# A change to a kernel

A Trainium2 kernel in raw Bass. Each change is traced through the code before it is run; then its result is given, and at the end why.

## The inputs

From the reference program:

~~~python
kernel_name = 'mk_xattn_ffn_d1_seqx_r8_f1d4cc'
~~~

The reference program's inputs, by name, type and shape:

~~~text
x: float32 [16, 64, 512]
ctx_4096: float32 [16, 64, 512]
fside_Bx32xSxS2_0: float32 [16, 32, 64, 64]
mask_BxSxS2_bk0: bool [16, 64, 64]
L0_xattn_Wq: float32 [512, 4096]
L0_xattn_Wk: float32 [512, 4096]
L0_xattn_Wv: float32 [512, 4096]
L0_xattn_Wo: float32 [4096, 512]
L0_ffn_base_W: float32 [512, 512]
L0_ffn_base_b: float32 [512]
L0_ffn_router_W: float32 [15, 512]
L0_ffn_router_b: float32 [15]
L0_ffn_A: float32 [8, 16, 512]
L0_ffn_B: float32 [8, 512, 16]
L0_ffn_expert_map: int32 [15]
~~~

## The kernel

This version passes the check below. Parts that the changes do not touch are left out, as marked.

~~~python
from contextlib import ExitStack
import concourse.bass as bass
from concourse import mybir
F32 = mybir.dt.float32
F32R = mybir.dt.float32r
U32 = mybir.dt.uint32
U8 = mybir.dt.uint8
I32 = mybir.dt.int32
ALU = mybir.AluOpType
ACT = mybir.ActivationFunctionType
AX = mybir.AxisListType
P = 128
B, S, D, H, DH = 16, 64, 512, 32, 128
T = B * S
NT = T // P
DC = D // P
HALF = T // 2
# ... lines 18 to 28 left out
TW = {2: 1, 3: 0, 4: 2, 6: 3}
RAW = {0: (0, 0), 1: (1, 0), 5: (1, 1)}
NV, NK, NQ = 16, 16, 16
NBLK = NV + NK + NQ
NSET = 4 + NK + NQ
QA = NV + NK
def wset(n):
# ... lines 36 to 50 stand in the diff
RB = 11
BASE = 16512
def xattn_ffn(nc, x, ctx_in, bias_in, mask_in, Wq, Wk, Wv, Wo, base_W, base_b, router_W, router_b,
# ... lines 54 to 68 left out
    with ExitStack() as stack:
        def at(name, offset, shape, dt=F32):
            return nc.alloc_sbuf_tensor_at(name, shape, dt, offset=BASE + offset)
        def bank(name):
            return stack.enter_context(nc.psum_tensor(name, [P, 512], F32))
        def sem(name):
            return stack.enter_context(nc.semaphore(name))
        R0 = 0
        co_hi = at("co_hi", R0, [P, 7, 2, HALF], F32R)
        co_lo = at("co_lo", R0 + 28672, [P, 7, 2, HALF], F32R)
# ... lines 79 to 100 left out
        wv_hi = at("wv_hi", R1, [P, 7, 2, HALF], F32R)
        wv_lo = at("wv_lo", R1 + 28672, [P, 7, 2, HALF], F32R)
# ... lines 103 to 114 left out
        ctx = at("ctx", R3, [P, NT, D])
        y = at("y", R3, [P, NT, D])
        R4 = 145408
        wv_raw = at("wv_raw", R4, [P, DC, 2 * HALF])
        madd = at("madd", R4, [P, NB, S])
        bias = [at(f"bias{i}", R4 + 2048 * (1 + i), [P, NB, S]) for i in range(2)]
        sc = at("sc", R4 + 6144, [P, NB, S])
        pr = [at(f"pr{i}", R4 + 8192 + 2048 * i, [P, NB, S]) for i in range(2)]
        pT = at("pT", R4 + 12288, [P, NT, S])
        wk_raw = [at(f"wk_raw{i}", R4 + 16384 + 4096 * i, [P, DC, 2 * DH]) for i in range(2)]
# ... lines 125 to 130 stand in the diff
        twv = at("twv", R5, [P, 4, 2, HALF])
        twk = at("twk", R5, [P, 4, 2, DH])
        xn = at("xn", R5 + 4096, [P, NX, D])
# ... lines 134 to 141 left out
        hwT_lo = at("hwT_lo", R6 + 1024, [P, 2, P], F32R)
        xn2 = at("xn2", R6 + 8192, [P, NX, D])
        R7 = R6 + 16384
# ... lines 145 to 150 stand in the diff
        some = at("some", r7, [P, NB])
        mx = at("mx", r7 + 32, [P, NB])
        sm = at("sm", r7 + 64, [P, NB])
# ... lines 154 to 161 left out
        pP = [bank("pP0"), bank("pP1")]
        pY = [bank("pY0"), bank("pY1")]
        pS = bank("pS")
        pT_ = bank("pT_")
# ... lines 166 to 175 left out
        def first_turn(j):
            return (pS, pO[0])[j % 2]
        def second_turn(j):
            return (pT_, pO[1])[j % 2]
        ld_ctx = [sem(f"ld_ctx{i}") for i in range(NT)]
        ld_x = [sem(f"ld_x{i}") for i in range(NT)]
        ld_v0 = [[sem(f"ld_v0_{r}{c}") for c in range(2)] for r in range(2)]
        ld_wv = sem("ld_wv")
        ld_wk = [sem("ld_wk0"), sem("ld_wk1")]
        ld_wo, ld_k, ld_v = sem("ld_wo"), sem("ld_k"), sem("ld_v")
        ld_bias = [sem("ld_bias0"), sem("ld_bias1")]
        ld_mask, ld_small, ld_ffn = sem("ld_mask"), sem("ld_small"), sem("ld_ffn")
        put = [[sem(f"put{i}_{n}") for n in range(4)] for i in range(2)]
        stored = sem("stored")
        made0, made, mask_made, msk, sel_made = sem("made0"), sem("made"), sem("mask_made"), sem("msk"), sem("sel_made")
        warmed = sem("warmed")
        ln_step, ve_made, rstd_made, xn_made = sem("ln_step"), sem("ve_made"), sem("rstd_made"), sem("xn_made")
        shift_made, xn2_made = sem("shift_made"), sem("xn2_made")
        turned, turned_hi, turned_lo = sem("turned"), sem("turned_hi"), sem("turned_lo")
# ... lines 195 to 201 stand in the diff
        c1_made, u_made, v_made = sem("c1_made"), sem("u_made"), sem("v_made")
        c11_made, c12_made, c21_made, c22_made = sem("c11_made"), sem("c12_made"), sem("c21_made"), sem("c22_made")
        wo_h, wo_l = sem("wo_h"), sem("wo_l")
        bias_made, s_full, s_read = sem("bias_made"), sem("s_full"), sem("s_read")
        sm_step, sub_made, exp_made, p_made = sem("sm_step"), sem("sub_made"), sem("exp_made"), sem("p_made")
        t_full, t_made = sem("t_full"), sem("t_made")
        o_full, o_hi, o_lo = sem("o_full"), sem("o_hi"), sem("o_lo")
        y_full, y_added = sem("y_full"), sem("y_added")
        fw_full, fw_hi, fw_lo = sem("fw_full"), sem("fw_hi"), sem("fw_lo")
        g_full, r_step, lg_made, ex_made, hw_made = (sem("g_full"), sem("r_step"), sem("lg_made"),
                                                     sem("ex_made"), sem("hw_made"))
        hwT_full, hwT_h, hwT_l = sem("hwT_full"), sem("hwT_h"), sem("hwT_l")
        yb_made, f_full, out_made = sem("yb_made"), sem("f_full"), sem("out_made")
# ... lines 215 to 228 left out
        def raw_block(w, r, c):
            raw, width = raw_of(w)
            return raw[:, 2 * r:2 * r + 2, c * width:(c + 1) * width]
        def tw_of(w):
            return twv if w < 4 else twk
        def w_source(w, slot):
            return tw_of(w)[:, TW[slot], :, :] if slot in TW else raw_block(w, *RAW[slot])
        def w_part(w, part):
            return ((wv_hi, wv_lo) if w < 4 else (wk_hi, wk_lo))[part]
        def a_part(j, part):
            return ((co_hi, co_lo) if j < 4 else (xo_hi, xo_lo))[part]
        def tile_cols(j):
            return slice(j % 4 * P, (j % 4 + 1) * P)
        def piece(n, i):
            if n < QA:
                return stage[n % 2][i][:, :]
            return q[:, i % 2, i // 2 * HALF:(i // 2 + 1) * HALF]
# ... lines 246 to 251 left out
        def wait_raw(eng, w, *blocks):
            if w == 0:
                for r, c in blocks:
                    eng.wait_ge(ld_v0[r][c], 16)
            elif w < 4:
                eng.wait_ge(ld_wv, 16 * w)
            else:
                eng.wait_ge(ld_wk[w % 2], 16 * ((w - 4) // 2 + 1))
# ... lines 260 to 270 left out
        def _(sp):
# ... lines 272 to 274 left out
            def load_ctx(t):
                sp.dma_start(ctx[:, t, :], ctx_d[:, t, :]).then_inc(ld_ctx[t], 16)
# ... lines 277 to 287 left out
            def load_bias(h):
                for f in range(2):
                    for i in range(2):
                        sp.dma_start(bias[h % 2][64 * f:64 * f + 64, i::2, :], bias_d[f, i, h]
                                     ).then_inc(ld_bias[h % 2], 16)
            def load_wo(i):
                sp.dma_start(wo_raw[:, :, :], wo_d[:, 2 * i:2 * i + 2, :]).then_inc(ld_wo, 16)
            def load_k(i):
                sp.dma_start(k[:, :, :], k_hbm[2 * i:2 * i + 2].rearrange("h p t -> p h t")).then_inc(ld_k, 16)
# ... lines 297 to 299 left out
            def store(n, i, made_):
                sp.wait_ge(made_, n + 1)
# ... lines 302 to 305 left out
                sp.dma_start(dst, stage[n % 2][i][:, :]).then_inc(put[n % 2][i], 16)
            load_ctx(0)
            load_wv0(0, 0)
            load_ctx(1)
# ... lines 310 to 317 stand in the diff
            for n in range(QA + 1):
                if n == QA:
                    for i in range(4):
                        sp.wait_ge(put[0][i], 16 * QA // 2)
# ... lines 322 to 328 left out
                if 0 < n:
                    store(n - 1, 2, c21_made)
                if n < QA:
                    store(n, 3, c22_made)
                if n in (0, 4, 8):
# ... lines 334 to 352 stand in the diff
            load_wk(22)
            sp.wait_ge(prod, DONE[QA - 1, 4])
            sp.dma_start(bb[:, :], base_b.partition_broadcast(P)).then_inc(ld_small, 16)
            sp.dma_start(rb[:, :], router_b.partition_broadcast(P)).then_inc(ld_small, 16)
            sp.dma_start(mapi[:, :], emap.partition_broadcast(P)).then_inc(ld_small, 16)
            for i in range(NP):
                if i + 23 < NSET:
                    load_wk(i + 23)
                if i + 1 < NP:
                    sp.wait_ge(s_read, 2 * i + 1)
                    load_bias(2 * i + 2)
                    sp.wait_ge(s_full, 2 * i + 2)
                    load_k(i + 1)
                    sp.wait_ge(s_read, 2 * i + 2)
                    load_bias(2 * i + 3)
                    sp.wait_ge(wo_l, i + 1)
                    load_wo(i + 1)
# ... lines 370 to 376 stand in the diff
                    for o in range(DC):
                        sp.dma_start(b_raw[:, o, :].rearrange("p (e r) -> p e r", e=E), b_d[:, o]
                                     ).then_inc(ld_ffn, 16)
            for t in range(NT):
                sp.wait_ge(out_made, t + 1)
                sp.dma_start(out_d[:, t, :], y[:, t, :]).then_inc(stored, 16)
            sp.wait_ge(stored, 16 * NT)
        @block.gpsimd
        def _(pool):
# ... lines 386 to 395 left out
            def sums_of_b(w):
# ... lines 397 to 402 left out
                nc.gpsimd.tensor_tensor(tw[:, 0, :, :], raw_block(w, 1, 1), raw_block(w, 0, 1), ALU.subtract
                                        ).then_inc(tw_made, 1)
                pool.wait_ge(w_lo[2], w)
                pool.wait_ge(tw_made, 4 * w + 1)
                nc.gpsimd.tensor_tensor(tw[:, 1, :, :], tw[:, 0, :, :], raw_block(w, 0, 0), ALU.add
                                        ).then_inc(tw_made, 1)
                pool.wait_ge(w_lo[4], w)
                nc.gpsimd.tensor_tensor(tw[:, 2, :, :], raw_block(w, 0, 1), raw_block(w, 0, 0), ALU.subtract
                                        ).then_inc(tw_made, 1)
                pool.wait_ge(w_lo[6], w)
                pool.wait_ge(tw_made, 4 * w + 2)
                nc.gpsimd.tensor_tensor(tw[:, 3, :, :], raw_block(w, 1, 0), tw[:, 1, :, :], ALU.subtract
                                        ).then_inc(tw_made, 1)
            def add_mask(h):
# ... lines 417 to 437 stand in the diff
                if n >= NV - 1:
                    sums_of_b(wset(n + 1))
                if 16 <= n < 28 and n % 3 == 1:
# ... lines 441 to 445 left out
            def lower_wo(i):
                pool.wait_ge(wo_h, i + 1)
                hi, lo = wo[i % 2]
# ... lines 449 to 458 left out
            for t in range(NT):
                b = t % NX
                if t >= NX:
                    pool.wait_ge(xn2_made, t - NX + 1)
# ... lines 463 to 466 left out
            for t in range(NT):
                pool.wait_ge(xn2_made, t + 1)
                nc.gpsimd.tensor_tensor(y[:, t, :], y[:, t, :], bb[:, :], ALU.add).then_inc(yb_made, 1)
        @block.scalar
        def _(act):
            act.wait_ge(made0, 2)
# ... lines 473 to 479 stand in the diff
                act.wait_ge(prod, DONE[n, 6])
                if n >= 2:
                    act.wait_ge(c21_made, n - 1)
                nc.scalar.copy(u_s[n % 2][:, :], x_bank(n)[:, :]).then_inc(u_made, 1)
            def copy_v(n):
                act.wait_ge(prod, DONE[n, 5])
                if n >= 1:
                    act.wait_ge(c22_made, n)
                nc.scalar.copy(v_s[:, :], x_bank(n)[:, :]).then_inc(v_made, 1)
            def copy_c12(n):
                act.wait_ge(prod, DONE[n, 3])
                wait_piece(act, n, 1)
                nc.scalar.copy(piece(n, 1), x_bank(n)[:, :]).then_inc(c12_made, 1)
# ... lines 493 to 501 stand in the diff
                nc.scalar.copy(w_part(w, 0)[:, slot, :, :], w_source(w, slot)).then_inc(w_hi[slot], 1)
            def first_high(j):
# ... lines 504 to 540 stand in the diff
                    higher(w, 1)
                    copy_u(n)
                    higher(w, 2)
# ... lines 544 to 550 stand in the diff
                    higher(late, 6)
                    copy_c12(n)
                    higher(w, 5)
                    higher(w, 6)
                    break
                if w is not None:
                    higher(w, 1)
                if late is not None:
# ... lines 559 to 572 stand in the diff
                act.wait_ge(sub_made, h + 1)
                nc.scalar.activation(pr[h % 2][:, :, :], sc[:, :, :], ACT.Exp).then_inc(exp_made, 1)
            def turned_p(h):
                act.wait_ge(t_full, h + 1)
                nc.scalar.copy(pT[:, :, :], pT_[:, :].rearrange("p (j q) -> p j q", q=64)).then_inc(t_made, 1)
            def o_high(h):
                i, s = h // 2, h % 2
                for n in range(2):
                    act.wait_ge(o_full, 2 * h + n + 1)
                    if s == 0 and n == 0 and i >= 2:
                        act.wait_ge(y_full, NT * (i - 1))
                    nc.scalar.copy(of_parity(oT[i % 2][0], s, n), pO[n][:, :].rearrange("p (t q) -> p t q", q=S)
                                   ).then_inc(o_hi, 1)
            def wo_high(i):
                act.wait_ge(ld_wo, 16 * (i + 1))
                if i >= 2:
                    act.wait_ge(y_full, NT * (i - 1))
                nc.scalar.copy(wo[i % 2][0][:, :, :], wo_raw[:, :, :]).then_inc(wo_h, 1)
            def split_ffn(n):
# ... lines 592 to 595 left out
                else:
                    nc.scalar.copy(dst, src).then_inc(fw_hi, 1)
            for i in range(NP - 1):
# ... lines 599 to 604 stand in the diff
                if w is not None:
                    higher(w, 1)
                exp(2 * i + 1)
                turned_p(2 * i)
# ... lines 609 to 636 left out
            for n in range(DC, NFW):
                split_ffn(n)
            for i in range(NT + 1):
                if i < NT:
# ... lines 641 to 652 stand in the diff
                act.wait_ge(lg_made, n + 1)
                tiles = slice(n * NRB, (n + 1) * NRB)
                nc.scalar.activation(ex[:, tiles, :], lg[:, tiles, :], ACT.Exp).then_inc(ex_made, 1)
            for t in range(NT):
                act.wait_ge(hwT_full, t + 1)
                nc.scalar.copy(hwT_hi[:, t % 2, :], pTurn[t % 2][:, 0:P]).then_inc(hwT_h, 1)
        @block.vector
        def _(dve):
            def lower(dst, src, hi, done):
                nc.vector.tensor_tensor(dst, src, hi.bitcast(F32), ALU.subtract).then_inc(done, 1)
            def lower_w(w, slot):
                dve.wait_ge(w_hi[slot], w + 1)
# ... lines 665 to 676 stand in the diff
                dve.wait_ge(prod, DONE[n, 4])
                wait_piece(dve, n, 2)
                nc.vector.tensor_tensor(piece(n, 2), y_bank(n)[:, :], u_s[n % 2][:, :], ALU.add).then_inc(c21_made, 1)
            def first_low(j):
                cols = tile_cols(j)
# ... lines 682 to 710 stand in the diff
            def aggregate(n):
                nc.vector.bn_aggr(mv[:, n % NX, :], st[:, n % NX, :]).then_inc(ln_step, 1)
            def plus_eps(n):
                b = n % NX
# ... lines 715 to 731 left out
                    plus_eps(m)
            def normalise(n):
                for m, t in ((2 * n, n), (2 * n + 1, n + 4)):
# ... lines 735 to 762 stand in the diff
                    lower_w(w, 0)
                    make_c11(n)
                    lower_w(w, 1)
                    lower_w(w, 2)
# ... lines 767 to 774 left out
                    lower_w(w, 6)
                    break
                if w is not None:
# ... lines 778 to 787 stand in the diff
                    sums_of_a(j)
                if w is not None:
                    lower_w(w, 2)
# ... lines 791 to 797 stand in the diff
                    dve.wait_ge(ld_mask, 64)
                    nc.vector.tensor_scalar(madd[:, :, :], mask8[:, :, :], -NEG, NEG, ALU.mult, ALU.add
                                            ).then_inc(mask_made, 1)
# ... lines 801 to 805 left out
            def split_ffn(n):
                dve.wait_ge(fw_hi, n + 1)
                dst, src = ffn_weight(n, 1)
                hi, _ = ffn_weight(n, 0)
# ... lines 810 to 821 left out
            def scores(h):
                dve.wait_ge(s_full, h + 1)
                dve.wait_ge(bias_made, h + 1)
                nc.vector.scalar_tensor_tensor(out=sc[:, :, :], in0=pS[:, :].rearrange("p (b k) -> p b k", k=S),
                                               scalar=SCALE, in1=bias[h % 2][:, :, :], op0=ALU.mult,
                                               op1=ALU.add).then_inc(s_read, 1)
                dve.wait_ge(s_read, h + 1)
                nc.vector.tensor_reduce(mx[:, :], sc[:, :, :], AX.X, ALU.max).then_inc(sm_step, 1)
                dve.wait_ge(sm_step, 4 * h + 1)
                nc.vector.tensor_tensor(sc[:, :, :], sc[:, :, :],
                                        mx[:, :].unsqueeze(2).to_broadcast([P, NB, S]),
                                        ALU.subtract).then_inc(sub_made, 1)
# ... lines 834 to 849 left out
            for i in range(NP - 1):
                n = QA + 1 + i
                w = next_set(n)
                h = 2 * i
# ... lines 854 to 863 stand in the diff
                if w is not None:
                    lower_w(w, 1)
# ... lines 866 to 959 left out
            for i in range(NT + 3):
# ... lines 961 to 969 left out
                if i >= 3:
                    t = i - 3
                    dve.wait_ge(turned_hi, t + 1)
                    cols = slice(t * P, (t + 1) * P)
# ... lines 974 to 987 left out
        def _(pe):
            def product(bank_, pairs, first=True, last=True, read_between=False):
                terms = [(a[i], b[j]) for a, b in pairs for i, j in ((0, 0), (1, 0), (0, 1))]
                for n, (a, b) in enumerate(terms):
# ... lines 992 to 1014 stand in the diff
                             for c in range(2)]
                dst = (x_bank if p in (1, 6, 5, 3) else y_bank)(n)
                product(dst[:, :], pairs, first=p in (1, 2, 7), last=p in (2, 3, 4), read_between=True).then_inc(prod, 1)
            def turn(src, dst):
                for c in range(DC):
                    mm = nc.tensor.transpose(dst[:, c * P:(c + 1) * P], src[:, c * P:(c + 1) * P], ident[:, :])
                mm.then_inc(turned, 1)
            def turn_ctx(t, dst):
# ... lines 1023 to 1029 stand in the diff
                else:
                    m = 2 * (j - 4)
                    pe.wait_ge(xn_made, m + 2)
                    turn(xn[:, m % NX, :], first_turn(j))
                    turn(xn[:, (m + 1) % NX, :], second_turn(j))
            def warm_up(count):
# ... lines 1036 to 1054 stand in the diff
            for n in range(2, QA):
                times(n, 1)
                times(n - 1, 3)
                times(n, 2)
# ... lines 1059 to 1064 stand in the diff
            for p in (1, 2, 6, 7, 5):
                times(QA, p)
            times(QA - 1, 3)
# ... lines 1068 to 1071 left out
            def scores(h):
                if h % 2 == 0:
                    pe.wait_ge(ld_k, 16 * (h // 2 + 1))
                    pe.wait_ge(c11_made, QA + h // 2 + 1)
                else:
                    pe.wait_ge(c12_made, QA + h // 2 + 1)
# ... lines 1078 to 1088 left out
            def turn_p(h):
                pe.wait_ge(p_made, h + 1)
                if h >= 1:
                    pe.wait_ge(t_made, h)
                for j in range(NB // 2):
                    mm = nc.tensor.transpose(pT_[:, j * P:(j + 1) * P],
                                             pr[h % 2][:, 2 * j:2 * j + 2, :].rearrange("p a k -> p (a k)"), ident[:, :])
                mm.then_inc(t_full, 1)
            def times_v(h):
                if h % 2 == 0:
                    pe.wait_ge(ld_v, 16 * (h // 2 + 1))
                pe.wait_ge(t_made, h + 1)
                if h >= 1:
                    pe.wait_ge(o_lo, 2 * h)
                s = h % 2
                for t in range(NT):
                    for d in range(2):
                        for i in range(2):
                            rows = slice(64 * i, 64 * i + 64)
                            mm = nc.tensor.matmul(pO[i][64 * d:64 * d + 64, t * S:(t + 1) * S],
                                                  v[rows, t, s * DH + 64 * d:s * DH + 64 * d + 64],
                                                  pT[rows, t, :], start=True, stop=True)
                            if t == NT - 1 and d == 1:
                                mm.then_inc(o_full, 1)
            def times_wo(pair, t, heads=(0, 1)):
# ... lines 1114 to 1122 left out
                cols = slice(t * P, (t + 1) * P)
# ... lines 1124 to 1128 left out
            def ffn_weights(n):
# ... lines 1130 to 1149 left out
                else:
                    for o in range(DC):
                        mm = nc.tensor.transpose(dst[:, o * P:(o + 1) * P], b_raw[:, o, :], ident[:, :])
                mm.then_inc(fw_full, 1)
# ... lines 1154 to 1159 stand in the diff
                scores(h + 1)
                times(n, 2)
                times_wo(i - 1, 1)
# ... lines 1163 to 1203 left out
            def xt_parts(t):
                cols = slice(t * P, (t + 1) * P)
# ... lines 1206 to 1214 left out
            def base(t):
# ... lines 1216 to 1219 left out
                product(pF[t % 4][:, :], [(xt, (fw[0][:, c, :], fw[1][:, c, :])) for c, xt in enumerate(xt_parts(t))],
                        last=False)
# ... lines 1222 to 1226 left out
            def lora(t):
                pe.wait_ge(hwT_l, t + 1)
                product(pF[t % 4][:, :], [((hwT_hi[:, t % 2, :], hwT_lo[:, t % 2, :]), (bt[0][:, :], bt[1][:, :]))],
                        first=False).then_inc(f_full, 1)
# ... lines 1231 to 1277 left out
~~~

## The check

Each version is built for the chip and then run in the instruction-level simulator with its race detector on. The run must end, and the outputs must be finite and agree with the reference within bounds. A version can fail by a data race, a semaphore race, a deadlock, NaN or inf, wrong values, a read of memory that it has not written, or a refusal by the build. The simulator fills memory that was never written with NaN and refuses most reads of bytes that still belong to an earlier tile. The race detector takes semaphore waits and drains, with what follows from them, as order. Queue order serves between TensorE's matmuls and transposes, except in the row-tile case below; on another engine it does not order a compute instruction's write after an earlier compute instruction's read, whatever the distance. It also counts as data races, when nothing orders them, two engines on one PSUM bank and 32-partition quadrant, reads included; two matmuls from different row tiles of one tiling mode into one bank and quadrant; and two Pool instructions in which different Q7 cores both read or both write the same 16 partitions, the cores being counted from each operand's start partition. A wait on an engine's compute instruction covers its earlier compute instructions. Most reads of SBUF or PSUM bytes last written under another tensor's name are refused, padding included.

## Change 1, to the kernel above

~~~diff
--- before.py
+++ after.py
@@ -36,15 +36,19 @@
     return n // 4 if n < NV else n - 12
 def last_of(w):
     return 4 * w + 3 if w < 4 else w + 12
-ORDER = [(0, 1), (1, 1), (0, 2), (1, 2), (0, 6), (0, 7), (0, 5), (0, 3), (0, 4), (1, 6), (1, 7), (1, 5)]
-for n_ in range(2, QA):
+ORDER = [(1, 1), (0, 2), (1, 2), (0, 4), (0, 3), (0, 7), (1, 6), (1, 7), (1, 5), (2, 1), (1, 3), (2, 2), (1, 4),
+         (2, 6), (2, 7), (2, 5)]
+for n_ in range(3, QA):
     ORDER += [(n_, 1), (n_ - 1, 3), (n_, 2), (n_ - 1, 4), (n_, 6), (n_, 7), (n_, 5)]
 ORDER += [(QA, p) for p in (1, 2, 6, 7, 5)] + [(QA - 1, 3), (QA - 1, 4), (QA, 3), (QA, 4)]
 for n_ in range(QA + 1, NBLK):
     ORDER += [(n_, p) for p in (1, 2, 6, 7, 5, 3, 4)]
 DONE = {step: i + 1 for i, step in enumerate(ORDER)}
-FIRST_TURN = [0, 1] + list(range(4, 16, 2))
-SECOND_TURN = [2, 3] + list(range(5, 17, 2))
+FIRST_TURN = [0, 1, 4, 6, 10, 12, 14, 16]
+SECOND_TURN = [2, 3, 5, 7, 11, 13, 15, 17]
+AGAIN = (8, 9)
+NTURN = 18
+SUM_ORDER = [1, 2, 3, 0, 4, 5, 6, 7]
 NFW = DC + DC // 2 + 1
 NX = 4
 NRB = NT // 2
@@ -125,6 +129,7 @@
         a_raw = at("a_raw", R4 + 16384, [P, D])
         r_raw = at("r_raw", R4 + 18432, [NR, D])
         b_raw = at("b_raw", R4 + 20480, [P, DC, ER])
+        b12 = [at("b12_hi", R4 + 16384, [P, 2, HALF], F32R), at("b12_lo", R4 + 20480, [P, 2, HALF], F32R)]
         low = [at("low_c", R2, [P, DC, P]), at("low_x", R4 + 6144, [P, DC, P])]
         sums_a = [at("sums_c", R2 + 2048, [P, 4, 2, P]), at("sums_x", R4 + 8192, [P, 4, 2, P])]
         R5 = R4 + 24576
@@ -145,6 +150,7 @@
         c1_s = at("c1_s", R7, [P, HALF])
         u_s = [at("u_s0", R7 + 2048, [P, HALF]), at("u_s1", R7 + 7168 + 416, [P, HALF])]
         v_s = at("v_s", R7 + 4096, [P, HALF])
+        a21 = [at("a21_hi", R7 + 7168 + 416, [P, 2, P], F32R), at("a21_lo", R7 + 7168 + 1440, [P, 2, P], F32R)]
         ident = at("ident", R7 + 6144, [P, P])
         mask8 = at("mask8", R7 + 6656, [P, NB, S], U8)
         r7 = R7 + 7168
@@ -195,7 +201,8 @@
         low_made, sum_step = sem("low_made"), sem("sum_step")
         a01_hi, a01_lo, a6_hi, a6_lo = sem("a01_hi"), sem("a01_lo"), sem("a6_hi"), sem("a6_lo")
         as_hi, as_lo = sem("as_hi"), sem("as_lo")
-        tw_made, t3_half, t1_first = sem("tw_made"), sem("t3_half"), sem("t1_first")
+        tw_made = sem("tw_made")
+        b12_h, b12_l, a21_h, a21_l = sem("b12_h"), sem("b12_l"), sem("a21_h"), sem("a21_l")
         w_hi = [sem(f"w_hi{i}") for i in range(7)]
         w_lo = [sem(f"w_lo{i}") for i in range(7)]
         prod = sem("prod")
@@ -310,8 +317,8 @@
             load_wv0(1, 0)
             load_ctx(4)
             load_wv0(0, 1)
+            load_ctx(5)
             load_wv0(1, 1)
-            load_ctx(5)
             for t in (2, 3):
                 load_ctx(t)
                 load_ctx(t + 4)
@@ -334,19 +341,20 @@
                     load_wv(n // 4 + 1)
                 if n == 6:
                     for t in range(NT):
-                        sp.wait_ge(turned, 8)
+                        sp.wait_ge(turned, 10)
                         sp.dma_start(y[:, t, :], x_d[:, t, :]).then_inc(ld_x[t], 16)
                 if n == 7:
                     for f in range(2):
                         for i in range(2):
                             sp.dma_start(mask8[64 * f:64 * f + 64, i::2, :], mask_d[f, i]).then_inc(ld_mask, 16)
                 if n in (9, 10):
+                    sp.wait_ge(prod, DONE[0, 7])
                     load_wk(n - 5)
-                if n == 30:
+                if n == 20:
+                    load_wo(0)
+                if n in (28, 29):
                     sp.wait_ge(as_lo, 8)
-                    load_bias(0)
-                    load_bias(1)
-                    load_wo(0)
+                    load_bias(n - 28)
             for i in range(4):
                 sp.wait_ge(put[1][i], 16 * QA // 2)
             load_v(0)
@@ -370,7 +378,7 @@
                     sp.wait_ge(o_full, 4 * (i + 1))
                     load_v(i + 1)
                 if i == NP - 2:
-                    sp.wait_ge(prod, 7 * NBLK)
+                    sp.wait_ge(prod, len(ORDER))
                     sp.dma_start(bw_raw[:, :, :], bw_d).then_inc(ld_ffn, 16)
                     sp.dma_start(a_raw[:, :], a_d).then_inc(ld_ffn, 16)
                     sp.dma_start(r_raw[:, :], router_W).then_inc(ld_ffn, 16)
@@ -417,21 +425,6 @@
                 pool.wait_ge(ld_bias[h % 2], 64 * (h // 2 + 1))
                 b = bias[h % 2]
                 nc.gpsimd.tensor_tensor(b[:, :, :], b[:, :, :], madd[:, :, :], ALU.add).then_inc(bias_made, 1)
-            def lower_w(w, slot):
-                pool.wait_ge(w_hi[slot], w + 1)
-                nc.gpsimd.tensor_tensor(w_part(w, 1)[:, slot, :, :], w_source(w, slot),
-                                        w_part(w, 0)[:, slot, :, :].bitcast(F32), ALU.subtract).then_inc(w_lo[slot], 1)
-            wait_raw(pool, 0, (0, 0), (0, 1), (1, 1))
-            nc.gpsimd.tensor_tensor(twv[:, 0, 1, :], wv_raw[:, 3, HALF:], wv_raw[:, 1, HALF:], ALU.subtract
-                                    ).then_inc(t3_half, 1)
-            nc.gpsimd.tensor_tensor(twv[:, 2, :, :], raw_block(0, 0, 1), raw_block(0, 0, 0), ALU.subtract
-                                    ).then_inc(t1_first, 1)
-            lower_w(0, 3)
-            pool.wait_ge(tw_made, 2)
-            wait_raw(pool, 0, (1, 0))
-            nc.gpsimd.tensor_tensor(twv[:, 3, :, :], raw_block(0, 1, 0), twv[:, 1, :, :], ALU.subtract
-                                    ).then_inc(tw_made, 2)
-            lower_w(0, 6)
             for n in range(QA + 1):
                 if n in (1, 5, 9):
                     sums_of_b(n // 4 + 1)
@@ -473,7 +466,7 @@
             nc.scalar.activation(warm[:, :], mhalf[:, :], ACT.Exp).then_inc(warmed, 1)
             def copy_p1(n):
                 act.wait_ge(prod, DONE[n, 1])
-                if n >= 1:
+                if n >= 2:
                     act.wait_ge(c11_made, n)
                 nc.scalar.copy(c1_s[:, :], x_bank(n)[:, :]).then_inc(c1_made, 1)
             def copy_u(n):
@@ -493,9 +486,7 @@
             def higher(w, slot):
                 if w >= 1 and w != 4:
                     act.wait_ge(prod, DONE[last_of(w - 1), PROD[slot]])
-                if w == 0 and slot == 4:
-                    act.wait_ge(t1_first, 1)
-                elif slot in TW:
+                if slot in TW:
                     act.wait_ge(tw_made, 4 * w + 1 + TW[slot])
                 else:
                     wait_raw(act, w, RAW[slot])
@@ -504,37 +495,49 @@
                 act.wait_ge(turned, FIRST_TURN[j] + 1)
                 nc.scalar.copy(a_part(j, 0)[:, 0:2, :, tile_cols(j)],
                                first_turn(j)[:, :].rearrange("p (k c t) -> p k c t", k=2, c=2)).then_inc(a01_hi, 1)
-            def second_rows(j):
+            def rows_out(j):
+                act.wait_ge(turned, AGAIN[1] + 1 if j == 0 else SECOND_TURN[j] + 1)
+                if j != 1:
+                    act.wait_ge(sum_step, 4 * SUM_ORDER.index(j))
+                nc.scalar.copy(low[j // 4][:, :, :], second_turn(j)[:, :].rearrange("p (c t) -> p c t", c=DC)
+                               ).then_inc(low_made, 1)
+            def last_high(j):
                 cols = tile_cols(j)
                 act.wait_ge(turned, SECOND_TURN[j] + 1)
-                if j >= 1:
-                    act.wait_ge(sum_step, 4 * j)
-                nc.scalar.copy(low[j // 4][:, :, :], second_turn(j)[:, :].rearrange("p (c t) -> p c t", c=DC)
-                               ).then_inc(low_made, 1)
                 nc.scalar.copy(a_part(j, 0)[:, 6, :, cols],
                                second_turn(j)[:, 2 * P:4 * P].rearrange("p (c t) -> p c t", c=2)).then_inc(a6_hi, 1)
             def sums_high(j):
-                act.wait_ge(sum_step, 4 * (j + 1))
+                act.wait_ge(sum_step, 4 * (SUM_ORDER.index(j) + 1))
                 nc.scalar.copy(a_part(j, 0)[:, 2:6, :, tile_cols(j)], sums_a[j // 4][:, :, :, :]).then_inc(as_hi, 1)
+            def piece_of_first(i, p, bank_, made_):
+                act.wait_ge(prod, DONE[0, p])
+                nc.scalar.copy(piece(0, i), bank_[:, :]).then_inc(made_, 1)
             first_high(0)
             higher(0, 0)
             first_high(1)
             higher(0, 1)
-            second_rows(0)
-            copy_p1(0)
-            sums_high(0)
+            last_high(0)
+            act.wait_ge(turned, SECOND_TURN[0] + 1)
+            nc.scalar.copy(a21[0][:, :, :], second_turn(0)[:, 0:2 * P].rearrange("p (c t) -> p c t", c=2)
+                           ).then_inc(a21_h, 1)
+            wait_raw(act, 0, (0, 1))
+            nc.scalar.copy(b12[0][:, :, :], raw_block(0, 0, 1)).then_inc(b12_h, 1)
+            rows_out(1)
+            last_high(1)
+            higher(0, 5)
+            piece_of_first(0, 2, pP[0], c11_made)
+            copy_p1(1)
+            sums_high(1)
             higher(0, 3)
             higher(0, 2)
+            piece_of_first(2, 4, pP[1], c21_made)
+            piece_of_first(1, 3, pP[0], c12_made)
+            piece_of_first(3, 7, pP[1], c22_made)
             higher(0, 4)
-            second_rows(1)
-            copy_u(0)
-            higher(0, 5)
-            sums_high(1)
-            copy_v(0)
-            higher(0, 6)
             for n in range(1, QA + 1):
                 w, late, j = next_set(n), late_set(n), prep_at(n)
-                copy_p1(n)
+                if n > 1:
+                    copy_p1(n)
                 if w is not None:
                     higher(w, 0)
                 if n == QA:
@@ -544,7 +547,8 @@
                     higher(w, 3)
                     copy_v(n)
                     higher(w, 4)
-                copy_c12(n - 1)
+                if n > 1:
+                    copy_c12(n - 1)
                 if late is not None:
                     higher(late, 5)
                 if n == QA:
@@ -559,14 +563,21 @@
                     higher(late, 6)
                 if j is not None:
                     first_high(j)
-                    second_rows(j)
+                    rows_out(j)
+                    last_high(j)
                 copy_u(n)
                 if w is not None:
                     higher(w, 2)
                     higher(w, 3)
                 if j is not None:
                     sums_high(j)
+                if n == 1:
+                    higher(0, 6)
+                if n == 2:
+                    rows_out(0)
                 copy_v(n)
+                if n == 2:
+                    sums_high(0)
                 if w is not None:
                     higher(w, 4)
             def exp(h):
@@ -599,6 +610,25 @@
                 n = QA + 1 + i
                 w = next_set(n)
                 copy_p1(n)
+                if i == 0:
+                    higher(w, 0)
+                    exp(0)
+                    higher(w, 1)
+                    copy_u(n)
+                    higher(w, 2)
+                    higher(w, 3)
+                    turned_p(0)
+                    exp(1)
+                    copy_v(n)
+                    higher(w, 4)
+                    o_high(0)
+                    wo_high(0)
+                    turned_p(1)
+                    copy_c12(n)
+                    higher(w, 5)
+                    o_high(1)
+                    higher(w, 6)
+                    continue
                 if w is not None:
                     higher(w, 0)
                 exp(2 * i)
@@ -641,12 +671,12 @@
                     b = i % NX
                     act.wait_ge(shift_made, i + 1)
                     if i >= NX:
-                        act.wait_ge(turned, 2 * NT + i - NX + 1)
+                        act.wait_ge(turned, NTURN + i - NX + 1)
                     nc.scalar.activation(xn2[:, b, :], y[:, i, :], ACT.Identity, scale=rstd[:, b:b + 1],
                                          bias=shift[:, b:b + 1]).then_inc(xn2_made, 1)
                 if i >= 1:
                     t = i - 1
-                    act.wait_ge(turned, 2 * NT + t + 1)
+                    act.wait_ge(turned, NTURN + t + 1)
                     nc.scalar.copy(xT_hi[:, :, t * P:(t + 1) * P],
                                    pTurn[t % 2][:, :].rearrange("p (c t) -> p c t", c=DC)).then_inc(turned_hi, 1)
             for n in range(NT // NRB):
@@ -665,12 +695,12 @@
                 lower(w_part(w, 1)[:, slot, :, :], w_source(w, slot), w_part(w, 0)[:, slot, :, :], w_lo[slot])
             def make_c11(n):
                 dve.wait_ge(prod, DONE[n, 2])
-                dve.wait_ge(c1_made, n + 1)
+                dve.wait_ge(c1_made, n)
                 wait_piece(dve, n, 0)
                 nc.vector.tensor_tensor(piece(n, 0), y_bank(n)[:, :], c1_s[:, :], ALU.add).then_inc(c11_made, 1)
             def make_c22(n):
                 dve.wait_ge(prod, DONE[n, 7])
-                dve.wait_ge(v_made, n + 1)
+                dve.wait_ge(v_made, n)
                 wait_piece(dve, n, 3)
                 nc.vector.tensor_tensor(piece(n, 3), y_bank(n)[:, :], v_s[:, :], ALU.add).then_inc(c22_made, 1)
             def make_c21(n):
@@ -682,29 +712,33 @@
                 dve.wait_ge(a01_hi, j + 1)
                 lower(a_part(j, 1)[:, 0:2, :, cols], first_turn(j)[:, :].rearrange("p (k c t) -> p k c t", k=2, c=2),
                       a_part(j, 0)[:, 0:2, :, cols], a01_lo)
+            def last_low(j):
+                cols = tile_cols(j)
+                dve.wait_ge(a6_hi, j + 1)
+                lower(a_part(j, 1)[:, 6, :, cols], second_turn(j)[:, 2 * P:4 * P].rearrange("p (c t) -> p c t", c=2),
+                      a_part(j, 0)[:, 6, :, cols], a6_lo)
             def sums_of_a(j):
-                cols, low_, s = tile_cols(j), low[j // 4], sums_a[j // 4]
+                low_, s, k = low[j // 4], sums_a[j // 4], SUM_ORDER.index(j)
                 one = first_turn(j)[:, :].rearrange("p (k c t) -> p k c t", k=2, c=2)
-                two_ = second_turn(j)[:, 2 * P:4 * P].rearrange("p (c t) -> p c t", c=2)
-                dve.wait_ge(low_made, j + 1)
-                if j >= 1:
-                    dve.wait_ge(as_lo, j)
+                dve.wait_ge(low_made, k + 1)
+                if k >= 1:
+                    dve.wait_ge(as_lo, k)
                 nc.vector.tensor_tensor(s[:, 2, :, :], low_[:, 0:2, :], low_[:, 2:4, :], ALU.add).then_inc(sum_step, 1)
                 if j >= 2:
                     first_low(j)
-                dve.wait_ge(sum_step, 4 * j + 1)
+                dve.wait_ge(sum_step, 4 * k + 1)
                 nc.vector.tensor_tensor(s[:, 0, :, :], s[:, 2, :, :], one[:, 0, :, :], ALU.subtract
                                         ).then_inc(sum_step, 1)
                 nc.vector.tensor_tensor(s[:, 1, :, :], one[:, 0, :, :], low_[:, 0:2, :], ALU.subtract
                                         ).then_inc(sum_step, 1)
-                dve.wait_ge(sum_step, 4 * j + 2)
+                dve.wait_ge(sum_step, 4 * k + 2)
                 nc.vector.tensor_tensor(s[:, 3, :, :], one[:, 1, :, :], s[:, 0, :, :], ALU.subtract
                                         ).then_inc(sum_step, 1)
-                dve.wait_ge(a6_hi, j + 1)
-                lower(a_part(j, 1)[:, 6, :, cols], two_, a_part(j, 0)[:, 6, :, cols], a6_lo)
+                if j >= 1:
+                    last_low(j)
             def sums_low(j):
                 cols = tile_cols(j)
-                dve.wait_ge(as_hi, j + 1)
+                dve.wait_ge(as_hi, SUM_ORDER.index(j) + 1)
                 lower(a_part(j, 1)[:, 2:6, :, cols], sums_a[j // 4][:, :, :, :], a_part(j, 0)[:, 2:6, :, cols], as_lo)
             def sums(n, t):
                 nc.vector.bn_stats(st[:, n % NX, :], y[:, t, :]).then_inc(ln_step, 1)
@@ -735,28 +769,46 @@
                     b = m % NX
                     dve.wait_ge(rstd_made, m + 1)
                     if m >= NX:
-                        dve.wait_ge(turned, 8 + m - NX + 1)
+                        dve.wait_ge(turned, 10 + m - NX + 1)
                     nc.vector.tensor_scalar(xn[:, b, :], y[:, t, :], mv[:, b, 0:1], rstd[:, b:b + 1],
                                             ALU.subtract, ALU.mult).then_inc(xn_made, 1)
+            def first_t3():
+                for rc in ((0, 1), (1, 1)):
+                    dve.wait_ge(ld_v0[rc[0]][rc[1]], 16)
+                nc.vector.tensor_tensor(twv[:, 0, :, :], raw_block(0, 1, 1), raw_block(0, 0, 1), ALU.subtract
+                                        ).then_inc(tw_made, 1)
+            def first_t2():
+                dve.wait_ge(tw_made, 1)
+                nc.vector.tensor_tensor(twv[:, 1, :, :], twv[:, 0, :, :], raw_block(0, 0, 0), ALU.add
+                                        ).then_inc(tw_made, 1)
+            def first_t1():
+                nc.vector.tensor_tensor(twv[:, 2, :, :], raw_block(0, 0, 1), raw_block(0, 0, 0), ALU.subtract
+                                        ).then_inc(tw_made, 1)
+            def first_t4():
+                dve.wait_ge(tw_made, 2)
+                nc.vector.tensor_tensor(twv[:, 3, :, :], raw_block(0, 1, 0), twv[:, 1, :, :], ALU.subtract
+                                        ).then_inc(tw_made, 1)
             lower_w(0, 0)
             first_low(0)
             first_low(1)
             lower_w(0, 1)
-            sums_of_a(0)
-            for rc in ((0, 0), (0, 1), (1, 1)):
-                dve.wait_ge(ld_v0[rc[0]][rc[1]], 16)
-            nc.vector.tensor_tensor(twv[:, 0, 0, :], wv_raw[:, 2, HALF:], wv_raw[:, 0, HALF:], ALU.subtract
-                                    ).then_inc(t3_half, 1)
-            dve.wait_ge(t3_half, 2)
-            nc.vector.tensor_tensor(twv[:, 1, :, :], twv[:, 0, :, :], raw_block(0, 0, 0), ALU.add).then_inc(tw_made, 2)
-            sums_low(0)
+            dve.wait_ge(a21_h, 1)
+            last_low(0)
+            lower(a21[1][:, :, :], second_turn(0)[:, 0:2 * P].rearrange("p (c t) -> p c t", c=2), a21[0][:, :, :],
+                  a21_l)
+            dve.wait_ge(b12_h, 1)
+            lower(b12[1][:, :, :], raw_block(0, 0, 1), b12[0][:, :, :], b12_l)
+            lower_w(0, 5)
+            first_t3()
+            first_t2()
+            sums_of_a(1)
+            sums_low(1)
             lower_w(0, 2)
-            make_c11(0)
+            make_c11(1)
+            lower_w(0, 3)
+            first_t1()
             lower_w(0, 4)
-            lower_w(0, 5)
-            sums_of_a(1)
-            make_c22(0)
-            sums_low(1)
+            first_t4()
             for n in range(1, QA + 1):
                 w, late, j = next_set(n), late_set(n), prep_at(n)
                 if n == QA:
@@ -778,10 +830,12 @@
                     lower_w(w, 0)
                 if late is not None:
                     lower_w(late, 5)
-                make_c11(n)
+                if n > 1:
+                    make_c11(n)
                 if w is not None:
                     lower_w(w, 1)
-                make_c21(n - 1)
+                if n > 1:
+                    make_c21(n - 1)
                 if late is not None:
                     lower_w(late, 6)
                 if j is not None:
@@ -791,7 +845,13 @@
                     lower_w(w, 3)
                 if j is not None:
                     sums_low(j)
+                if n == 1:
+                    lower_w(0, 6)
+                if n == 2:
+                    sums_of_a(0)
                 make_c22(n)
+                if n == 2:
+                    sums_low(0)
                 if w is not None:
                     lower_w(w, 4)
                 if n == 15:
@@ -854,10 +914,13 @@
                 scores(h)
                 if w is not None:
                     lower_w(w, 0)
+                if i == 0:
+                    make_c11(n)
                 weights(h)
                 add_tile(i - 1, 0)
                 scores(h + 1)
-                make_c11(n)
+                if i > 0:
+                    make_c11(n)
                 add_tile(i - 1, 1)
                 weights(h + 1)
                 add_tile(i - 1, 2)
@@ -992,23 +1055,31 @@
                     mm = nc.tensor.matmul(bank_, a, b, start=first and n == 0, stop=last and n == len(terms) - 1,
                                           skip_group_check=read_between)
                 return mm
+            def of_slots(j, slot, w):
+                cols, hi, lo = tile_cols(j), w_part(w, 0), w_part(w, 1)
+                return [((co_hi[:, slot, c, cols], co_lo[:, slot, c, cols]), (hi[:, slot, c, :], lo[:, slot, c, :]))
+                        for c in range(2)]
             def times(n, p):
                 w, slot = wset(n), SLOT[p]
                 pe.wait_ge(w_lo[slot], w + 1)
-                if n < 4 or n == QA:
-                    j = n if n < 4 else 7
-                    pe.wait_ge(a01_lo if slot < 2 else (a6_lo if slot == 6 else as_lo), j + 1)
+                if n <= 4 or n == QA:
+                    j = 7 if n == QA else n % 4
+                    if 2 <= slot <= 5:
+                        pe.wait_ge(as_lo, SUM_ORDER.index(j) + 1)
+                    else:
+                        pe.wait_ge(a6_lo if slot == 6 else a01_lo, j + 1)
                 if p in (1, 2):
                     before = n - 1 if n > QA else n - 2
-                    if before >= 0:
+                    if n == 2:
+                        pe.wait_ge(c12_made if p == 1 else c22_made, 1)
+                    elif before >= 0:
                         pe.wait_ge(c12_made if p == 1 else c21_made, before + 1)
                 else:
-                    pe.wait_ge({6: c1_made, 7: c11_made, 5: u_made, 3: v_made, 4: c22_made}[p], n + 1)
+                    pe.wait_ge({6: c1_made, 7: c11_made, 5: u_made, 3: v_made, 4: c22_made}[p],
+                               n + 1 if p in (7, 4) else n)
                 hi, lo = w_part(w, 0), w_part(w, 1)
                 if n < NV:
-                    cols = tile_cols(n)
-                    pairs = [((co_hi[:, slot, c, cols], co_lo[:, slot, c, cols]), (hi[:, slot, c, :], lo[:, slot, c, :]))
-                             for c in range(2)]
+                    pairs = of_slots(n, slot, w)
                 else:
                     ah, al = (co_hi, co_lo) if n < QA else (xo_hi, xo_lo)
                     pairs = [((hi[:, slot, c, :], lo[:, slot, c, :]), (ah[:, slot, c, :], al[:, slot, c, :]))
@@ -1023,7 +1094,13 @@
                 pe.wait_ge(ld_ctx[t], 16)
                 turn(ctx[:, t, :], dst)
             def turn_pair(j):
-                pe.wait_ge(a6_lo, j - 1)
+                if j == 2:
+                    pe.wait_ge(a6_lo, 1)
+                    pe.wait_ge(a21_l, 1)
+                elif j == 4:
+                    pe.wait_ge(as_lo, 4)
+                else:
+                    pe.wait_ge(a6_lo, j - 1)
                 if j < 4:
                     turn_ctx(j, first_turn(j))
                     turn_ctx(j + 4, second_turn(j))
@@ -1036,19 +1113,43 @@
                 for _ in range(count):
                     nc.tensor.transpose(pY[1][:, 0:P], ident[:, :], ident[:, :])
             pe.wait_ge(made, 1)
+            cols0 = tile_cols(0)
+            a21_b12 = [((a21[0][:, c, :], a21[1][:, c, :]), (b12[0][:, c, :], b12[1][:, c, :])) for c in range(2)]
+            a11_b12 = [((co_hi[:, 0, c, cols0], co_lo[:, 0, c, cols0]), (b12[0][:, c, :], b12[1][:, c, :]))
+                       for c in range(2)]
+            a21_b11 = [((a21[0][:, c, :], a21[1][:, c, :]), (wv_hi[:, 0, c, :], wv_lo[:, 0, c, :])) for c in range(2)]
+            a22_b21 = [((co_hi[:, 6, c, cols0], co_lo[:, 6, c, cols0]), (wv_hi[:, 1, c, :], wv_lo[:, 1, c, :]))
+                       for c in range(2)]
+            a12_b22 = [((co_hi[:, 1, c, cols0], co_lo[:, 1, c, cols0]), (wv_hi[:, 5, c, :], wv_lo[:, 5, c, :]))
+                       for c in range(2)]
+            a22_b22 = [((co_hi[:, 6, c, cols0], co_lo[:, 6, c, cols0]), (wv_hi[:, 5, c, :], wv_lo[:, 5, c, :]))
+                       for c in range(2)]
             warm_up(8)
             turn_ctx(0, first_turn(0))
             warm_up(4)
             turn_ctx(1, first_turn(1))
             warm_up(8)
-            times(0, 1)
+            pe.wait_ge(w_lo[0], 1)
+            pe.wait_ge(a01_lo, 1)
+            product(pP[0][:, :], of_slots(0, 0, 0), last=False)
             times(1, 1)
             turn_ctx(4, second_turn(0))
-            times(0, 2)
+            pe.wait_ge(w_lo[1], 1)
+            product(pP[0][:, :], of_slots(0, 1, 0), first=False).then_inc(prod, 1)
             times(1, 2)
             turn_ctx(5, second_turn(1))
-            for p in (6, 7, 5, 3, 4):
-                times(0, p)
+            pe.wait_ge(a21_l, 1)
+            product(pP[1][:, :], a21_b11, last=False)
+            pe.wait_ge(a6_lo, 1)
+            product(pP[1][:, :], a22_b21, first=False).then_inc(prod, 1)
+            pe.wait_ge(c11_made, 1)
+            pe.wait_ge(b12_l, 1)
+            product(pP[0][:, :], a11_b12, last=False)
+            pe.wait_ge(w_lo[5], 1)
+            product(pP[0][:, :], a12_b22, first=False).then_inc(prod, 1)
+            pe.wait_ge(c21_made, 1)
+            product(pP[1][:, :], a21_b12, last=False)
+            product(pP[1][:, :], a22_b22, first=False).then_inc(prod, 1)
             turn_pair(2)
             for p in (6, 7, 5):
                 times(1, p)
@@ -1059,6 +1160,10 @@
                 times(n - 1, 4)
                 if prep_at(n) is not None:
                     turn_pair(prep_at(n))
+                if n == 2:
+                    pe.wait_ge(a6_lo, 3)
+                    turn(ctx[:, 0, :], first_turn(0))
+                    turn(ctx[:, 4, :], second_turn(0))
                 times(n, 6)
                 times(n, 7)
                 times(n, 5)
@@ -1154,6 +1259,21 @@
             for i in range(NP - 1):
                 n = QA + 1 + i
                 h = 2 * i
+                if i == 0:
+                    scores(0)
+                    times(n, 1)
+                    times(n, 2)
+                    scores(1)
+                    times(n, 6)
+                    times(n, 7)
+                    turn_p(0)
+                    times(n, 5)
+                    times_v(0)
+                    turn_p(1)
+                    times(n, 3)
+                    times_v(1)
+                    times(n, 4)
+                    continue
                 scores(h)
                 times(n, 1)
                 times_wo(i - 1, 0)
~~~

### Trace

1. Hunks in order.
- `ORDER`, `FIRST_TURN`, `SECOND_TURN`: new schedule; `AGAIN`, `NTURN = 18` and `SUM_ORDER` added.
- `b12` at R4+16384 and +20480; `a21` at R7+7584 and +8608.
- Semaphores `t3_half`, `t1_first` removed; `b12_h`, `b12_l`, `a21_h`, `a21_l` added.
- SP: `load_ctx(5)` earlier; `turned` 8 becomes 10; `load_wk` waits on `DONE[0, 7]`; `load_wo(0)` at n=20; biases at 28 and 29; `len(ORDER)`.
- Pool: set 0 prologue removed.
- ACT: tile 0 pieces copied directly; `second_rows` split into `rows_out` and `last_high`; tile 0 sums at n=2; i=0 written out.
- DVE: counts of `c1_made` and `v_made`, sums by `SUM_ORDER`, t3, t2, t1, t4, `make_c11` moved at i=0.
- PE: tile 0 by eight ordinary block products, tile 0 turned again at n=2, i=0 reordered.

2. `prod` against `ORDER`. PE increments: `times(1,1)` 1, c11 2, `times(1,2)` 3, c21 4, c12 5, c22 6, then (1,6), (1,7), (1,5) are 7 to 9, and n=2 gives (2,1), (1,3), (2,2), (1,4), (2,6), (2,7), (2,5) as 10 to 16. This equals the list. (0,1), (0,6) and (0,5) vanish; `copy_p1(0)`, `copy_u(0)` and `copy_v(0)` vanish too. `higher(1, slot)` looks up tile 3, which has all seven.

3. Algebra of tile 0. `raw_block(0,0,1)` is B12, slots 0, 1, 5 are B11, B21, B22; A slots 0, 1, 6 are A11, A12, A22, and `a21` takes the first 2P columns of the second turn. The pairs give A11B11+A12B21, A21B11+A22B21, A11B12+A12B22, A21B12+A22B22, copied to pieces 0, 2, 1, 3. Correct.

4. Banks. `x_bank` and `y_bank` are left out. Is pP[1] already in use by `times(1,1)`? The wait `before = n - 1 if n > QA else n - 2`, with pY needed later for Wo, fits pP for even tiles and pY for odd ones. The new waits `c12_made` for (2,1) and `c22_made` for (2,2) match the last readers of pP[0] and pP[1] under that mapping. PE rewrites pP[0] after `c11_made` 1 and pP[1] after `c21_made` 1. The first group of each pair uses `last=False` and the second `first=False`, with nothing else entering that bank between.

5. Space. `b12_hi` covers 16384 to 20480 of R4 and `b12_lo` 20480 to 24576, where R5 starts; `wv_raw` ends at 16384. They share `wk_raw`, whose first load follows prod 6, the last b12 product, and PE waited on `b12_l`. `a21` is 7584 to 9632, exactly `u_s1`. Its next writer `copy_u(1)` waits for prod 7, after every a21 product.

6. Shared increments: can two engines race on one count? `c11_made` 1 is ACT's; DVE's second follows `c1_made >= 1`, from a later ACT copy. `c21_made`: `make_c21(1)` follows prod 13, and PE had waited on `c21_made >= 1`. `c22_made`: `make_c22(1)` waits `v_made >= 1`, a later ACT copy. `tw_made` is DVE's to 4, then Pool's; set 1's raw data overwrite what t4 and t1 read. The waits of `load_wv` are left out, so nothing printed shows a fault.

7. Shifted counts. `c1_made`, `u_made`, `v_made` now start at tile 1, so n matches in `times`, `make_c11` and `make_c22`. `copy_p1(2)` waits `c11_made >= 2`, the reader of tile 1's `c1_s`. `copy_v(1)` needs 1, ACT's own. At n=33 the counts are 33 for `c1_made` and 34 for `c11_made`, reachable.

8. Turns. `turned`: tiles 0, 1, 4, 5 give 1 to 4, pair 2 gives 5 and 6, pair 3 gives 7 and 8, again gives 9 and 10, pair 4 gives 11 and 12. The lists agree, as do `10 + m - NX + 1` and NTURN 18. Pair 2 overwrites pS and pT_: `a6_lo` 1 and `a21_l` 1 follow every tile 0 read on DVE, which itself waited on ACT's `a21_h`. Pair 3 needs `a6_lo` 2, tile 1's end. The repeat needs `a6_lo` 3, tile 2's end. Pair 4 needs `as_lo` 4, the end of tile 0's sums. The ctx bytes survive until `turned >= 10`.

9. Sums. Order 1, 2, 3, 0, 4. `rows_out(2)` waits 4, (3) waits 8, (0) waits 12, (4) waits 16. DVE for tile 0: `low_made` 4, `as_lo` 3, steps 13 and 14; `first_low` and `last_low` are skipped because already done. `times(4,p)` needs `as_lo` 4 for slots 2 to 5, now explicit through `n <= 4`. ACT reads pT_ while DVE reads pS; no bank is shared at once.

10. Start-up deadlock? ACT's `higher(0,3)` needs `tw_made` 1, given before DVE's `sums_of_a(1)`. DVE reaches `make_c11(1)` with prod 3 and `c1_made` 1. ACT's `higher(0,4)` needs t1, and its three piece copies need only prod 6, which rests on `a21_l`, `b12_l`, `w_lo[5]`, all earlier on DVE. t4 reads block (1,0): `w_hi[1]`, waited on in `lower_w(0, 1)`, follows ACT's wait for that load. Slot 6 is raised at n=1 and lowered before `make_c22(1)`, and PE needs it only at (1,4). No cycle.

11. The i=0 passage. PE: scores 0, products 1 and 2, scores 1, 6, 7. `times(33,7)` needs `c11_made` 34; DVE's `make_c11` now stands before `weights(0)`, needing prod of (33,2) and `c1_made` 33. Then exp(0), p, turn_p(0), u, product 5, v, `times_v(0)`, turn_p(1), 3, `times_v(1)`, 4. ACT follows this order, with every slot once; `times_v(1)` needs `o_lo` 2 after `o_high(0)`. The DVE tail is left out, but DVE's printed part agrees.

12. `load_wo(0)` at n=20: does its destination still belong to something? `wo_raw`'s place is left out. By n=20 SP has waited for `c21_made` 20, so wv data are finished; only an overlap with the x preparation could hurt. Biases still follow `as_lo >= 8`. Unsettled, without evidence of a fault.

13. Weighing. No printed line yields a race, cycle or wrong operand. The riskiest new access is the second turn of tile 0 into pS and pT_, closed by `pe.wait_ge(a6_lo, 3)` and then `pe.wait_ge(as_lo, 4)`. The early `load_wo(0)` remains the residual risk. The forecast is a pass.

Verdict before the run: it passes the check (chance of passing: 77 in 100).

### Result

The version passed the check. It also gave the right result on a Trainium2 chip.

## Why change 1 passed

A near version failed with a data race:

~~~text
PsumBankConflict: PSUM bank conflict (core 0): DVE READ(pT_) and the earlier Activation READ(pT_) both use PSUM bank 5, partitions 0-31, and nothing orders them: the earlier instruction is Activation instruction #7 and engine DVE is only synchronized with Activation instructions through #6.
Prior Instruction I-1411 : ACT TensorCopy wait:S[turned]>=3 out=[dt.float32r@a21_hi_133_set:[[256, 128], [1, 256]]] in=[dt.float32@pT__set:[[512, 128], [1, 256]]]  update:S[a21_h]++1
[cut]
~~~

From that version to this one:

~~~diff
--- before.py
+++ after.py
@@ -696,10 +696,10 @@
             def make_c11(n):
                 dve.wait_ge(prod, DONE[n, 2])
-                dve.wait_ge(c1_made, n + 1)
+                dve.wait_ge(c1_made, n)
                 wait_piece(dve, n, 0)
                 nc.vector.tensor_tensor(piece(n, 0), y_bank(n)[:, :], c1_s[:, :], ALU.add).then_inc(c11_made, 1)
             def make_c22(n):
                 dve.wait_ge(prod, DONE[n, 7])
-                dve.wait_ge(v_made, n + 1)
+                dve.wait_ge(v_made, n)
                 wait_piece(dve, n, 3)
                 nc.vector.tensor_tensor(piece(n, 3), y_bank(n)[:, :], v_s[:, :], ALU.add).then_inc(c22_made, 1)
@@ -793,6 +793,6 @@
             first_low(1)
             lower_w(0, 1)
+            dve.wait_ge(a21_h, 1)
             last_low(0)
-            dve.wait_ge(a21_h, 1)
             lower(a21[1][:, :, :], second_turn(0)[:, 0:2 * P].rearrange("p (c t) -> p c t", c=2), a21[0][:, :, :],
                   a21_l)
@@ -1076,5 +1076,6 @@
                         pe.wait_ge(c12_made if p == 1 else c21_made, before + 1)
                 else:
-                    pe.wait_ge({6: c1_made, 7: c11_made, 5: u_made, 3: v_made, 4: c22_made}[p], n + 1)
+                    pe.wait_ge({6: c1_made, 7: c11_made, 5: u_made, 3: v_made, 4: c22_made}[p],
+                               n + 1 if p in (7, 4) else n)
                 hi, lo = w_part(w, 0), w_part(w, 1)
                 if n < NV:
~~~

The tightest place is bank `pT_` at start-up. ACT reads it twice for tile 0: `last_high(0)`, which raises `a6_hi`, then the copy into `a21[0]`, which raises `a21_h`. DVE's `last_low(0)` reads the same bank, and its own wait, `dve.wait_ge(a6_hi, j + 1)`, covers only the first ACT read. The passing version puts `dve.wait_ge(a21_h, 1)` before `last_low(0)`, so both ACT reads precede both DVE reads.

The near version had that wait after `last_low(0)`. Its message names DVE READ(pT_) against I-1411, the copy to `a21_hi` that updates `a21_h`, with DVE synchronized only through Activation instruction #6. The DVE read is likely `last_low(0)`. The rule comes from the stated check and the message, and the Trainium skill's PSUM page agrees: two engines on one bank and quadrant collide, reads included.

The other two hunks correct counts. With `copy_p1(0)` gone, `make_c11(1)` would wait for `c1_made` 2, while `copy_p1(2)` waits for `c11_made` 2: a cycle behind the reported fault, not run. Waiting for `n` closes it, since `copy_p1(n)` is the nth increment.

The trace in hindsight. The forecast was right. Step 7 decided the shifted counts. Step 8 names the bank's decisive wait, "itself waited on ACT's `a21_h`", but uses it only to protect PE's overwrite by pair 2. The ACT against DVE read pair on `pT_` at start-up was never tested, and step 13 ranks a different access as riskiest, so the main risk was closed only in part. Steps 4, 6, 11 and 12 rest partly on left-out lines (`x_bank`, `load_wv`, the DVE tail, the place of `wo_raw`), and step 10 on the unprinted `SLOT`. The pass settles step 12's doubt over `load_wo(0)` for the checker, and the right chip result shows no harm in that run.

To carry over. When one engine's PSUM copy is split into two reads with separate semaphores, check that another engine reading that bank waits for the later one. When a loop's first call is dropped, recount every wait on its semaphore.
